# Moving the FFN hidden-block division and rescale of the FP4 quantiser from GpSimd to VectorE in the kernel's tail

A Trainium2 kernel in raw Bass, reviewed for correctness before it was run.

## The reference

~~~python
import numpy as np
import jax
import jax.numpy as jnp
def _softmax(x, axis=-1):
    return jax.nn.softmax(x, axis=axis)
def _gelu(x):
    return jax.nn.gelu(x, approximate=True)
def _silu(x):
    return jax.nn.silu(x)
def _sigmoid(x):
    return jax.nn.sigmoid(x)
def _layernorm(x, axis=-1, eps=1e-05):
    m = jnp.mean(x, axis=axis, keepdims=True)
    v = jnp.var(x, axis=axis, keepdims=True)
    return (x - m) / jnp.sqrt(v + eps)
def _scatter_add(tgt, idx, src, axis=0):
    return tgt.at[idx].add(src)
def _segment_sum(src, seg, n):
    return jax.ops.segment_sum(src, seg, n)
kernel_name = 'mk_seq_preln_d1_jaxref_r8_5925ab'
def setup_inputs(seed: int=0):
    np.random.seed(seed)
    _w = jnp.asarray
    def _L0_attn_setup():
        import jax, jax.numpy as jnp
        import numpy as np
        DIM = 128
        HEADS = 16
        DIM_HEAD = 64
        INNER = HEADS * DIM_HEAD
        key = jax.random.key(seed)
        kx, kqkv, kwo, kbo = jax.random.split(key, 4)
        x = jax.random.normal(kx, (4, 256, DIM), dtype=jnp.float32)
        w_qkv = jax.random.normal(kqkv, (DIM, 3 * INNER), dtype=jnp.float32) * (1.0 / np.sqrt(DIM))
        w_out = jax.random.normal(kwo, (INNER, DIM), dtype=jnp.float32) * (1.0 / np.sqrt(INNER))
        b_out = jax.random.normal(kbo, (DIM,), dtype=jnp.float32) * 0.01
        return {'x': x, 'w_qkv': w_qkv, 'w_out': w_out, 'b_out': b_out}
    _L0_attn_in = _L0_attn_setup()
    def _L0_ffn_setup():
        import jax, jax.numpy as jnp
        import numpy as np
        BLOCK = 16
        _GRID = jnp.array([0.0, 0.5, 1.0, 1.5, 2.0, 3.0, 4.0, 6.0], dtype=jnp.float32)
        _MID = jnp.array([0.25, 0.75, 1.25, 1.75, 2.5, 3.5, 5.0], dtype=jnp.float32)
        def fp4_quant_dequant(x):
            shape = x.shape
            xb = x.reshape(shape[:-1] + (shape[-1] // BLOCK, BLOCK))
            scale = jnp.max(jnp.abs(xb), axis=-1, keepdims=True) / 6.0
            scale = jnp.maximum(scale, jnp.float32(1e-12))
            xn = xb / scale
            idx = jnp.searchsorted(_MID, jnp.abs(xn))
            q = _GRID[idx] * jnp.sign(xn) * scale
            return q.reshape(shape)
        def fp4_linear(x, w):
            xq = fp4_quant_dequant(x)
            wq = fp4_quant_dequant(w)
            return jnp.einsum('bsk,nk->bsn', xq, wq)
        key = jax.random.key(seed)
        k1, k2, k3, k4 = jax.random.split(key, 4)
        H, I = (128, 352)
        x = jax.random.normal(k1, (4, 512, H), dtype=jnp.float32)
        w_gate = jax.random.normal(k2, (I, H), dtype=jnp.float32) * 0.02
        w_up = jax.random.normal(k3, (I, H), dtype=jnp.float32) * 0.02
        w_down = jax.random.normal(k4, (H, I), dtype=jnp.float32) * 0.02
        return {'x': x, 'w_gate': w_gate, 'w_up': w_up, 'w_down': w_down}
    _L0_ffn_in = _L0_ffn_setup()
    _d = {'L0_attn_x': _L0_attn_in['x'], 'L0_attn_w_qkv': _L0_attn_in['w_qkv'], 'L0_attn_w_out': _L0_attn_in['w_out'], 'L0_attn_b_out': _L0_attn_in['b_out'], 'L0_ffn_w_gate': _L0_ffn_in['w_gate'], 'L0_ffn_w_up': _L0_ffn_in['w_up'], 'L0_ffn_w_down': _L0_ffn_in['w_down']}
    _x0 = _d['L0_attn_x']
    _d['L0_attn_x'] = jax.random.normal(jax.random.fold_in(jax.random.key(seed), 1), (1, 2048, 128), dtype=_x0.dtype)
    del _x0
    return _d
def reference(L0_attn_x, L0_attn_w_qkv, L0_attn_w_out, L0_attn_b_out, L0_ffn_w_gate, L0_ffn_w_up, L0_ffn_w_down):
    def _L0_attn_ref(x, w_qkv, w_out, b_out):
        import jax, jax.numpy as jnp
        import numpy as np
        DIM = 128
        HEADS = 16
        DIM_HEAD = 64
        INNER = HEADS * DIM_HEAD
        b, n, _ = x.shape
        scale = 1.0 / np.sqrt(DIM_HEAD)
        qkv = x @ w_qkv
        q, k, v = jnp.split(qkv, 3, axis=-1)
        reshape = lambda z: z.reshape(b, n, HEADS, DIM_HEAD).transpose(0, 2, 1, 3)
        q, k, v = (reshape(q), reshape(k), reshape(v))
        sim = jnp.einsum('bhid,bhjd->bhij', q, k) * scale
        attn = jax.nn.softmax(sim, axis=-1)
        out = jnp.einsum('bhij,bhjd->bhid', attn, v)
        out = out.transpose(0, 2, 1, 3).reshape(b, n, INNER)
        return out @ w_out + b_out
    def _L0_ffn_ref(x, w_gate, w_up, w_down):
        import jax, jax.numpy as jnp
        import numpy as np
        BLOCK = 16
        _GRID = jnp.array([0.0, 0.5, 1.0, 1.5, 2.0, 3.0, 4.0, 6.0], dtype=jnp.float32)
        _MID = jnp.array([0.25, 0.75, 1.25, 1.75, 2.5, 3.5, 5.0], dtype=jnp.float32)
        def fp4_quant_dequant(x):
            shape = x.shape
            xb = x.reshape(shape[:-1] + (shape[-1] // BLOCK, BLOCK))
            scale = jnp.max(jnp.abs(xb), axis=-1, keepdims=True) / 6.0
            scale = jnp.maximum(scale, jnp.float32(1e-12))
            xn = xb / scale
            idx = jnp.searchsorted(_MID, jnp.abs(xn))
            q = _GRID[idx] * jnp.sign(xn) * scale
            return q.reshape(shape)
        def fp4_linear(x, w):
            xq = fp4_quant_dequant(x)
            wq = fp4_quant_dequant(w)
            return jnp.einsum('bsk,nk->bsn', xq, wq)
        gate = fp4_linear(x, w_gate)
        y = fp4_linear(x, w_up)
        h = jax.nn.silu(gate) * y
        return fp4_linear(h, w_down)
    x = L0_attn_x
    x = x + _L0_attn_ref(_layernorm(x, axis=-1), L0_attn_w_qkv, L0_attn_w_out, L0_attn_b_out)
    x = x + _L0_ffn_ref(_layernorm(x, axis=-1), L0_ffn_w_gate, L0_ffn_w_up, L0_ffn_w_down)
    return x
_drawn_inputs = setup_inputs
def setup_inputs(seed=0):
    import zlib
    import numpy as np
    out = dict(_drawn_inputs(seed))
    spreads = {}
    factors = {'L0_attn_b_out': 5.528,
     'L0_ffn_w_gate': 5.535,
     'L0_ffn_w_up': 5.282,
     'L0_ffn_w_down': 5.296}
    for name, (base, spread) in spreads.items():
        noise = np.random.default_rng([zlib.crc32(name.encode()), seed]).standard_normal(out[name].shape)
        drawn = base * np.exp(spread * noise) if base else spread * noise
        out[name] = jnp.asarray(drawn.astype(out[name].dtype))
    for name, factor in factors.items():
        out[name] = (out[name] * factor).astype(out[name].dtype)
    return out
~~~

## The kernel before

This version passed the check below.

Parts that the change does not touch are left out, as marked.

~~~python
from contextlib import ExitStack
import numpy as np
import concourse.bass as bass
from concourse import mybir
F32 = mybir.dt.float32
F32R = mybir.dt.float32r
BF16 = mybir.dt.bfloat16
I32 = mybir.dt.int32
ACT = mybir.ActivationFunctionType
ALU = mybir.AluOpType
AX = mybir.AxisListType
P = 128
N = 2048
DIM = 128
HEADS = 16
DH = 64
FF = 352
BLOCK = 16
EPS = 1e-5
SCALE = DH ** -0.5
PAIRS = HEADS // 2
QC = 512
CHUNKS = N // QC
TQ = QC // P
STEPS = N // P
BODY = 2 * CHUNKS
UNITS = PAIRS * CHUNKS
ITERS = UNITS // BODY
HALF = QC // 2
GROUPS_MX = CHUNKS // 2
ITEMS = GROUPS_MX * TQ
MAX_STEPS = 2 * ITEMS
AHEAD = 4
MAX_LAND = 128
SLOTS = 2 * ITEMS
LOWEST = -3.0e38
P_BUFS = 4
Q_BUFS = 4
POOL_TILES = 13
POOL_ADDS = POOL_TILES - 1
DVE_ADDS = STEPS - POOL_TILES - 1
END_POOL = list(range(0, STEPS - 2, 2))
END_DVE = [t for t in range(STEPS) if t not in END_POOL]
K_AT, RAW_AT, DEN_AT, Q_AT, PROJ_AT, V_AT = 1, 3, 5, 9, 11, (13, 15)
MISC_AT = {K_AT: "K", RAW_AT: "raw", DEN_AT: "den", Q_AT: "Q", PROJ_AT: "proj", V_AT[0]: "V0", V_AT[1]: "V1"}
INVERT_AT = {DEN_AT: (0, 1), DEN_AT + 1: (2,), DEN_AT + 2: (3,)}
BACK = 2
V_TILES = TQ // 2
START = 1
ZEROED = 3
WEIGHTS_AT = {6: {RAW_AT: "gate", V_AT[0]: "up"}, 7: {RAW_AT: "down"}}
PRO_KQ = CHUNKS + 2
FF_TILES = [(0, 128), (128, 128), (256, 96)]
GROUPS = N // (TQ * P)
PRO_MM = ([("Q", 0), ("T", 0), ("T", 1), ("raw", 0), ("raw", 1), ("K", 0), ("K", 1), ("T", 2), ("T", 3), ("max", 0), ("max", 1),
           ("K", 2), ("K", 3), ("Q", 1)]
          + [step for s in range(2, MAX_STEPS + 2) for step in (("max", s), ("V", s - 2))] + [("max", s) for s in range(MAX_STEPS + 2, MAX_STEPS + AHEAD)])
PRO_BANK = {("Q", 0): 0, ("K", 0): 1, ("K", 1): 2, ("K", 2): 3, ("K", 3): 0, ("Q", 1): 1, ("raw", 0): 4, ("raw", 1): 5,
            ("T", 0): 6, ("T", 1): 7, ("T", 2): 6, ("T", 3): 7, ("V", 0): 2, ("V", 1): 3, ("V", 2): 0, ("V", 3): 2}
PRO_MADE = [step for step in PRO_MM if step[0] in ("Q", "K", "raw")]
PRO_HI = [step for step in PRO_MM if step[0] in ("Q", "K")]
TILE_DONE = {MAX_STEPS - 2 * (TQ - 1 - t): t for t in range(TQ)}
PRO_NEED = {0: ("K", 1), MAX_STEPS // 2: ("K", 3), MAX_STEPS: ("Q", 1)}
PRO_DVE = ([("T", 0), ("T", 1), ("lo", ("Q", 0)), ("lo", ("K", 0)), ("lo", ("K", 1)), ("T", 2), ("T", 3),
            ("max", 1), ("lo", ("K", 2)), ("max", 2), ("lo", ("K", 3)), ("max", 3), ("lo", ("Q", 1))]
           + [step for s in range(4, MAX_STEPS + AHEAD) for step in [("max", s)] + ([("neg", TILE_DONE[s])] if s in TILE_DONE else [])])
PRO_LO = [n for what, n in PRO_DVE if what == "lo"]
PRO_AFTER = {("K", 0): ("Q", 0), ("K", 3): ("Q", 0), ("Q", 1): ("K", 0), ("V", 0): ("K", 1), ("V", 1): ("K", 2), ("V", 2): ("K", 3)}
XHAT_DVE = N // P // 2
WX = 6 * DIM + FF
QUANTS = [("w", 0), ("x", 0), ("x", 1), ("x", 2), ("x", 3), ("h", 0), ("h", 1), ("h", 2), ("h", 3)]
EARLY = 4
PE_ORDER = ([("T", 0), ("T", 1), ("gu", 0), ("gu", 1), ("proj", 0), ("T", 2)] + [("gu", k) for k in range(2, 12)]
            + [("T", 3), ("gu", 12), ("gu", 13), ("ht", 0), ("gu", 14), ("ht", 1), ("down", 0), ("gu", 15)]
            + [step for k in range(2, 16) for step in (("ht", k), ("down", k - 1))] + [("down", 15)])
ACT_ORDER = ([("T", 0), ("T", 1), ("silu", 0), ("silu", 1), ("T", 2), ("sign", 4), ("abs", 4)]
             + [("silu", k) for k in range(2, 6)] + [("sign", 5), ("silu", 6), ("abs", 5), ("silu", 7)]
             + [("silu", 8), ("silu", 9), ("sign", 6), ("silu", 10), ("abs", 6), ("silu", 11)]
             + [("T", 3), ("silu", 12), ("silu", 13), ("ht", 0), ("sign", 7), ("silu", 14), ("ht", 1), ("silu", 15)]
             + [("abs", 7), ("ht", 2), ("sign", 8), ("ht", 3), ("abs", 8)] + [("ht", k) for k in range(4, 16)])
POOL_ORDER = [("times", 3), ("over", 4), ("over", 5), ("times", 4), ("over", 6), ("times", 5), ("over", 7),
              ("times", 6), ("over", 8), ("times", 7), ("times", 8)]
SPLIT = 2.0 ** 22 + 1
BELOW = 1 - 2.0 ** -24
def pro_pair(s):
    return s % 2 if s < MAX_STEPS + 2 else 0
def skipped(name, w, last):
    return last and ((name in ("raw", "K", "V0", "V1") and w >= CHUNKS) or (name == "Q" and w >= BODY - 2))
def misc_at(w, last):
    uses = {j: name for j, name in MISC_AT.items() if not skipped(name, w, last)}
    if last:
        uses |= WEIGHTS_AT.get(w, {})
    return dict(sorted(uses.items()))
def misc_no(it, w, name, last):
    order = [(v, n) for v in range(BODY) for n in misc_at(v, last).values()]
    if last:
        order += [(BODY, "den"), (BODY, "proj")]
    return it * (BODY * len(MISC_AT)) + order.index((w, name))
def misc_before(it, w, last):
    return it * (BODY * len(MISC_AT)) + sum(len(misc_at(v, last)) for v in range(w))
def kq_no(it, w, name, last):
    order = [(v, n) for v in range(BODY) for n in ("K", "Q") if not skipped(n, v, last)]
    return it * (BODY * 2) + PRO_KQ + order.index((w, name)) + 1
def v_no(it, w, half, last):
    order = [(v, n) for v in range(BODY) for n in range(2) if not skipped(f"V{n}", v, last)]
    return it * (BODY * 2) + order.index((w, half)) + 1
def block_kernel(nc, x_in, w_qkv, w_out, b_out, w_gate, w_up, w_down, out):
    ctx = ExitStack()
    with ctx:
        def sb(name, shape, dt=F32, stack=ctx):
            return stack.enter_context(nc.sbuf_tensor(name, shape, dt))
        def sem(name):
            return ctx.enter_context(nc.semaphore(name))
        y = sb("y", [P, N // P, DIM])
        xhat_hi = sb("xhat_hi", [P, N], F32R)
        xhat_lo = sb("xhat_lo", [P, N], F32R)
        ident = sb("ident", [P, P])
        wx = sb("wx", [P, WX])
        wgu_t = sb("wgu_t", [P, 2 * FF])
        wd_t = sb("wd_t", [P, 3, DIM])
        stats = sb("stats", [P, N // P, 6])
        mv = sb("mv", [P, N // P, 2])
        root = sb("root", [P, 3, N // P])
        shift = sb("shift", [P, N // P])
        amax = sb("amax", [P, TQ * FF // BLOCK])
        bscale = sb("bscale", [P, 3, TQ * FF // BLOCK])
        binv = sb("binv", [P, 3, TQ * FF // BLOCK])
        NX, NH = TQ * DIM, TQ * FF
        steps = ExitStack()
        dx_hi = sb("dx_hi", [P, N], F32R, steps)
        dx_lo = sb("dx_lo", [P, N], F32R, steps)
        steps.close()
        xq = sb("xq", [P, N])
        fx = sb("fx", [P, NX])
        scaled, split = [sb("scaled0", [P, NH])], [sb("split0", [P, NH])]
        sign, grid = [sb("sign0", [P, NH], BF16)], [sb("grid0", [P, NH], BF16)]
        attn = ExitStack()
        k_hi, k_lo, k_raw, vv = [], [], [], []
        for i in range(2):
            k_hi.append(sb(f"k_hi{i}", [P, N], F32R, attn))
            k_lo.append(sb(f"k_lo{i}", [P, N], F32R, attn))
            k_raw.append(sb(f"k_raw{i}", [P, CHUNKS * HALF], F32R, attn))
            vv.append(sb(f"vv{i}", [P, STEPS, P], F32, attn))
        q_hi = [sb(f"q_hi{i}", [P, QC], F32R, attn) for i in range(Q_BUFS)]
        q_lo = [sb(f"q_lo{i}", [P, QC], F32R, attn) for i in range(Q_BUFS)]
        mrow = sb("mrow", [P, QC], F32R, attn)
        rise = sb("rise", [P, 2, QC], F32, attn)
        turn = sb("turn", [1, 2], F32, attn)
        summed = sb("summed", [P, 2, QC], BF16, attn)
        ones_r = sb("ones_r", [P, P], F32R, attn)
        probs = sb("probs", [P, P_BUFS, 2, QC], F32, attn)
        acc_pool = sb("acc_pool", [P, 2, 2, QC], F32, attn)
        acc_dve = sb("acc_dve", [P, 2, 2, QC], F32, attn)
        o_raw = sb("o_raw", [P, 2, QC], F32, attn)
# ... lines 155 to 167 left out
        attn.close()
        scaled.append(sb("scaled1", [P, NH]))
        split.append(sb("split1", [P, NH]))
        sign.append(sb("sign1", [P, NH], BF16))
        grid.append(sb("grid1", [P, NH], BF16))
        xq_t = sb("xq_t", [P, N])
        hh = sb("hh", [P, 2, NH])
# ... lines 175 to 177 left out
        s_ps = ctx.enter_context(nc.psum_tensor("s_ps", [P, 2, 2, QC], F32))
        mx_ps = ctx.enter_context(nc.psum_tensor("mx_ps", [P, 2, QC], F32))
        o_ps = ctx.enter_context(nc.psum_tensor("o_ps", [P, QC], F32))
        misc_ps = ctx.enter_context(nc.psum_tensor("misc_ps", [P, QC], F32))
# ... lines 182 to 227 left out
        mrow_landed = sem("mrow_landed")
        f_scale = sem("f_scale")
        f_div = sem("f_div")
        f_sign = sem("f_sign")
        f_abs = sem("f_abs")
        f_grid = sem("f_grid")
        f_quant = sem("f_quant")
        f_xt = sem("f_xt")
        f_xt_copied = sem("f_xt_copied")
        f_gu = sem("f_gu")
        f_silu = sem("f_silu")
        f_h = sem("f_h")
        f_ht = sem("f_ht")
        f_ht_copied = sem("f_ht_copied")
        f_down = sem("f_down")
# ... lines 243 to 271 left out
        def runs(last, u, s):
            return not last or u < BODY or (u == BODY and s == 0)
        def by_block(a):
            return a.rearrange("p (b e) -> p b e", e=BLOCK)
        def each_block(a, n):
            return a.unsqueeze(2).to_broadcast([P, n, BLOCK])
        def quantised(n):
            kind, g = QUANTS[n]
            if kind == "w":
                return wx[:, :], wx[:, :], WX
            if kind == "x":
                return fx[:, :], xq[:, g * NX:(g + 1) * NX], NX
            return hh[:, g % 2, :], hq[:, g % 2, :], NH
        def buf(n):
            return n % 2 if n >= EARLY else 0
        def before(n):
            return max((m for m in range(n) if buf(m) == buf(n)), default=None)
        def mx_bank(h, pair=0):
            return banks[4 + 2 * pair + h]
# ... lines 291 to 337 left out
        def _(pool):
# ... lines 339 to 373 left out
            def over_scale(n):
                src, _dst, width = quantised(n)
                nb = width // BLOCK
                pool.wait_ge(f_scale, n + 1)
                if before(n) is not None:
                    pool.wait_ge(f_grid, before(n) + 1)
                pool.tensor_tensor(by_block(scaled[buf(n)][:, 0:width]), by_block(src),
                                   each_block(binv[:, n % 3, 0:nb], nb), ALU.mult).then_inc(f_div, 1)
            def times_scale(n):
                kind, g = QUANTS[n]
                _src, dst, width = quantised(n)
                nb = width // BLOCK
                pool.wait_ge(f_grid, n + 1)
                if kind == "h" and g >= 2:
                    pool.wait_ge(f_ht, TQ * (g - 1))
                pool.tensor_tensor(by_block(dst), by_block(grid[buf(n)][:, 0:width]),
                                   each_block(bscale[:, n % 3, 0:nb], nb), ALU.mult).then_inc(f_quant, 1)
            def body(it, last):
                for w in range(BODY):
# ... lines 393 to 413 left out
            body(ITERS - 1, True)
            for what, n in POOL_ORDER:
                over_scale(n) if what == "over" else times_scale(n)
        @block.scalar
        def _(act):
# ... lines 419 to 468 left out
            def signs(n):
                src, _dst, width = quantised(n)
                act.wait_ge(f_scale, n + 1)
                if before(n) is not None:
                    act.wait_ge(f_grid, before(n) + 1)
                act.activation(sign[buf(n)][:, 0:width], src, ACT.Sign).then_inc(f_sign, 1)
            def sizes(n):
                width = quantised(n)[2]
                act.wait_ge(f_div, n + 1)
                act.activation(scaled[buf(n)][:, 0:width], scaled[buf(n)][:, 0:width], ACT.Abs, scale=BELOW) \
                    .then_inc(f_abs, 1)
            def weights_t(name):
# ... lines 481 to 525 left out
            for what, n in ACT_ORDER:
# ... lines 527 to 538 left out
                else:
                    act.wait_ge(f_ht, n + 1)
                    if n >= 2:
                        act.wait_ge(f_down, n - 1)
# ... lines 543 to 547 left out
        def _(dve):
            step = [0]
            def inc(ins):
                step[0] += 1
                ins.then_inc(dve_step, 1)
            def settle():
                dve.wait_ge(dve_step, step[0])
            def moments(tiles):
                for t in tiles:
                    inc(dve.bn_stats(stats[:, t, :], y[:, t, :]))
                spreads(tiles)
            def spreads(tiles):
                settle()
                for t in tiles:
                    inc(dve.bn_aggr(mv[:, t, :], stats[:, t, :]))
                settle()
                inc(dve.tensor_scalar(root[:, 0, tiles[0]:tiles[-1] + 1], mv[:, tiles[0]:tiles[-1] + 1, 1],
                                      EPS, None, ALU.add))
            def inverse_root(tiles):
                v, r, a = (root[:, i, tiles[0]:tiles[-1] + 1] for i in range(3))
                settle()
                inc(dve.tensor_scalar(a.bitcast(I32), v.bitcast(I32), 1, None, ALU.logical_shift_right))
                settle()
                inc(dve.tensor_scalar(r.bitcast(I32), a.bitcast(I32), -1.0, float(0x5F3759DF), ALU.mult, ALU.add))
                for _ in range(3):
                    settle()
                    inc(dve.scalar_tensor_tensor(a, v, -0.5, r, ALU.mult, ALU.mult))
                    settle()
                    inc(dve.tensor_tensor(a, a, r, ALU.mult))
                    settle()
                    inc(dve.scalar_tensor_tensor(r, a, 1.5, r, ALU.add, ALU.mult))
            def normalised(tiles, dst, ready=None):
                settle()
                for i, t in enumerate(tiles):
                    ins = dve.tensor_scalar(dst[:, i * DIM:(i + 1) * DIM], y[:, t, :], mv[:, t, 0:1],
                                            root[:, 1, t:t + 1], ALU.subtract, ALU.mult)
                    if ready is None:
                        inc(ins)
                    else:
                        ins.then_inc(ready, 1)
            def grid_step(n, k):
                width = quantised(n)[2]
                a, c, g = scaled[buf(n)][:, 0:width], split[buf(n)][:, 0:width], grid[buf(n)][:, 0:width]
                if k == 0:
                    dve.wait_ge(f_abs, n + 1)
                    inc(dve.tensor_scalar(c, a, SPLIT, SPLIT, ALU.mult, ALU.max))
                elif k == 1:
                    settle()
                    inc(dve.tensor_tensor(a, c, a, ALU.subtract))
                elif k == 2:
                    settle()
                    if before(n) is not None:
                        dve.wait_ge(f_quant, before(n) + 1)
                    inc(dve.tensor_tensor(g, c, a, ALU.subtract))
                else:
                    settle()
                    dve.wait_ge(f_sign, n + 1)
                    dve.tensor_tensor(g, g, sign[buf(n)][:, 0:width], ALU.mult).then_inc(f_grid, 1)
            def grid_value(n):
                for k in range(4):
                    grid_step(n, k)
            def block_scales(n):
                src, _dst, width = quantised(n)
                nb, b = width // BLOCK, n % 3
                if n >= 3:
                    dve.wait_ge(f_quant, n - 2)
                settle()
                inc(dve.tensor_reduce(amax[:, 0:nb], by_block(src), AX.X, ALU.max, apply_absolute_value=True))
                settle()
                inc(dve.tensor_scalar(bscale[:, b, 0:nb], amax[:, 0:nb], 1.0 / 6.0, 1e-12, ALU.mult, ALU.max))
                settle()
                dve.reciprocal(binv[:, b, 0:nb], bscale[:, b, 0:nb]).then_inc(f_scale, 1)
            def quant_x(g):
                tiles = range(g * TQ, (g + 1) * TQ)
                moments(tiles)
                inverse_root(tiles)
                normalised(tiles, fx)
                block_scales(QUANTS.index(("x", g)))
            def k_low(i, c, ps):
                cols = slice(c * QC, (c + 1) * QC)
                return dve.tensor_tensor(k_lo[i][:, cols], ps, k_hi[i][:, cols].bitcast(F32), ALU.subtract)
            def q_low(i, ps):
                return dve.tensor_tensor(q_lo[i][:, :], ps, q_hi[i][:, :].bitcast(F32), ALU.subtract)
            def max_slot(s, count, pair=0):
                h, i = (0, s // 2) if s % 2 else (1, (s // 2 - 1) % ITEMS)
                slot = i // TQ * 2 * TQ + h * TQ + i % TQ
                dve.wait_ge(mx_ready, count + 1)
                dve.wait_ge(mx_rise, count)
                dve.memset(turn[0:1, s % 2:s % 2 + 1], 0.0)
                dve.tensor_tensor_reduce(summed[:, s % 2, :], mx_bank(h, pair), rise[:, h, :], 1.0, LOWEST, ALU.add, ALU.max,
                                         part_max[:, slot:slot + 1]).then_inc(mx_free, 1)
            def neg_maximum(t, count, no, landed=None):
                dve.wait_ge(mx_free, count)
                if landed is not None:
                    dve.wait_ge(mrow_landed, landed)
                dve.tensor_reduce(neg_max[:, :].rearrange("p (h t) -> p h t", t=TQ)[:, :, t],
                                  part_max[:, :].rearrange("p (k h t) -> p h t k", k=GROUPS_MX, t=TQ)[:, :, t, :],
                                  AX.X, ALU.max, negate=True).then_inc(negmax_ready, 1)
                dve.wait_ge(negmax_ready, no)
            def invert(it, w, last, t):
                cols = slice(t * P, (t + 1) * P)
                dve.wait_ge(misc_ready, misc_no(it, w, "den", last) + 1)
                ins = dve.reciprocal(rden[:, cols], misc_ps[:, cols])
                if t == TQ - 1:
                    ins.then_inc(misc_free, 1)
            def normalise(it, w, last):
                dve.wait_ge(misc_free, misc_no(it, w, "den", last) + START + 1)
                dve.wait_ge(o_copied, at(it, 1, w, 1))
                dve.tensor_tensor(o_norm[:, :], o_raw[:, (w - 1) % 2, :], rden[:, :], ALU.mult).then_inc(o_normed, 1)
            def add_projection(it, w, last):
                c = (w - 1) % CHUNKS
                yc = y[:, c * TQ:(c + 1) * TQ, :]
                dve.wait_ge(misc_ready, misc_no(it, w, "proj", last) + 1)
                dve.tensor_tensor(yc, yc, misc_ps[:, :].rearrange("p (t d) -> p t d", t=TQ), ALU.add) \
                    .then_inc(misc_free, 1)
            def add_values(it, w, last, half):
                first = w % CHUNKS * TQ + half * V_TILES
                parts = misc_ps[:, :].rearrange("p (t f d) -> p t f d", f=2, d=P)
                dve.wait_ge(misc_ready, misc_no(it, w, f"V{half}", last) + 1)
                tiles = vv[1 - par(w)][:, first:first + V_TILES, :]
                dve.tensor_copy(tiles, parts[:, :, 0, :]).then_inc(v_copied, 1)
                dve.wait_ge(v_copied, v_no(it, w, half, last))
                dve.tensor_tensor(tiles, tiles, parts[:, :, 1, :], ALU.add).then_inc(misc_free, 1)
            def split_weights(i, count):
                dve.wait_ge(wqkv_high, count)
                dve.tensor_tensor(wqkv_lo[i][:, :, :], wqkv[:, :, :], wqkv_hi[i][:, :, :].bitcast(F32), ALU.subtract) \
                    .then_inc(wqkv_split, 1)
            for g in range(GROUPS):
                dve.wait_ge(x_loaded[g], 16)
                for t in range(g * TQ, (g + 1) * TQ):
                    inc(dve.bn_stats(stats[:, t, :], y[:, t, :]))
            spreads(range(N // P))
            inverse_root(range(N // P))
            settle()
            dve.scalar_tensor_tensor(shift[:, :], mv[:, :, 0], -1.0, root[:, 1, :], ALU.mult, ALU.mult).then_inc(shift_ready, 1)
            normalised(range(XHAT_DVE), xhat, xhat_ready)
            split_weights(0, 1)
            for g in range(CHUNKS):
                cols = slice(g * QC, (g + 1) * QC)
                dve.wait_ge(xt_high, g + 1)
                dve.tensor_tensor(xhat_lo[:, cols], banks[g], xhat_hi[:, cols].bitcast(F32), ALU.subtract) \
                    .then_inc(xt_split, 1)
            dve.sem_inc(den_acc, START)
            dve.sem_inc(o_normed, START + 1)
            dve.sem_inc(misc_free, START)
# ... lines 693 to 710 left out
            def body(it, last):
                for w in range(BODY):
                    sums = acc_dve[:, w % 2, :, :]
                    for j in range(STEPS):
# ... lines 715 to 724 left out
                        done = TILE_DONE.get(j + AHEAD)
                        if done is not None and runs(last, u, s):
                            neg_maximum(done, max_no(it, w, j) + 1, at(it, TQ, w, TQ + done + 1),
                                        at(it, MAX_LAND, w, MAX_LAND) if done == 0 else None)
                        if j == K_AT and not skipped("K", w, last):
                            dve.wait_ge(hi_done, kq_no(it, w, "K", last))
                            k_low(1 - par(w), w % CHUNKS, misc_ps[:, :]).then_inc(misc_free, 1)
                        for t in INVERT_AT.get(j, ()):
                            invert(it, w, last, t)
                        if j == DEN_AT + 3:
                            normalise(it, w, last)
                        if j == Q_AT and not skipped("Q", w, last):
                            dve.wait_ge(hi_done, kq_no(it, w, "Q", last))
                            q_low((w + 2) % Q_BUFS, misc_ps[:, :]).then_inc(misc_free, 1)
                        if j == PROJ_AT:
                            add_projection(it, w, last)
                        if j in V_AT and not skipped(MISC_AT[j], w, last):
                            add_values(it, w, last, V_AT.index(j))
                        if w % CHUNKS == 2 and j == 3 and not last:
                            split_weights(par(w), it * 2 + w // CHUNKS + 3)
                        if last and w == CHUNKS and j == PROJ_AT + 3:
                            dve.wait_ge(ffw_loaded, 80)
                            block_scales(0)
                        if last and w > CHUNKS:
                            tiles = range((w - CHUNKS - 1) * TQ, (w - CHUNKS) * TQ)
                            if 3 <= j <= 6:
                                grid_step(w - CHUNKS - 1, j - 3)
                            if j == PROJ_AT + 1:
                                dve.wait_ge(misc_free, misc_no(it, w, "proj", last) + START + 1)
                                moments(tiles)
                            if j == PROJ_AT + 2:
                                inverse_root(tiles)
                            if j == PROJ_AT + 3:
                                normalised(tiles, fx)
                            if j == PROJ_AT + 4:
                                block_scales(w - CHUNKS)
                        if last and w == BODY - 1:
                            continue
                        if j == POOL_TILES + 1:
                            dve.wait_ge(p_ready, after(it, STEPS, w, j + 1))
                            dve.tensor_tensor(sums, probs[:, (j - 1) % P_BUFS, :, :], probs[:, j % P_BUFS, :, :],
                                              ALU.add).then_inc(dve_adds, 1)
                        if j > POOL_TILES + 1:
                            dve.wait_ge(p_ready, after(it, STEPS, w, j + 1))
                            dve.wait_ge(dve_adds, at(it, DVE_ADDS, w, j - POOL_TILES - 1 + DVE_ADDS))
                            dve.tensor_tensor(sums, sums, probs[:, j % P_BUFS, :, :], ALU.add).then_inc(dve_adds, 1)
            with dve.Fori(0, ITERS - 1) as it:
                body(it, False)
            body(ITERS - 1, True)
            for t in range(TQ):
                invert(ITERS - 1, BODY, True, t)
            normalise(ITERS - 1, BODY, True)
            def hidden(k):
                g = k // TQ
                if g >= 2 and k % TQ == 0:
                    dve.wait_ge(f_div, QUANTS.index(("h", g - 2)) + 1)
                    dve.wait_ge(f_sign, QUANTS.index(("h", g - 2)) + 1)
                dve.wait_ge(f_silu, k + 1)
                dve.tensor_tensor(hh[:, g % 2, (k % TQ) * FF:(k % TQ + 1) * FF], silu[:, k % 2, :],
                                  banks[2 * (k % 2) + 1][:, 0:FF], ALU.mult).then_inc(f_h, 1)
            def finish(g):
                yg = y[:, g * TQ:(g + 1) * TQ, :]
                dve.wait_ge(f_down, TQ * (g + 1))
                dve.tensor_tensor(yg, yg, banks[7].rearrange("p (t d) -> p t d", t=TQ), ALU.add).then_inc(f_out, 1)
            grid_value(EARLY - 1)
            add_projection(ITERS - 1, BODY, True)
            dve.wait_ge(misc_free, misc_no(ITERS - 1, BODY, "proj", True) + START + 1)
            quant_x(GROUPS - 1)
            for g in range(GROUPS):
                h = QUANTS.index(("h", g))
                for k in range(TQ):
                    hidden(TQ * g + k)
                    if g:
                        grid_step(h - 2, k)
                dve.wait_ge(f_h, TQ * (g + 1))
                block_scales(h)
            finish(0)
            grid_value(h - 1)
            finish(1)
            grid_value(h)
            finish(2)
            finish(3)
        @block.tensor
        def _(pe):
            def project(ps, i, part, c, hi, lo):
                cols = slice(c * QC, (c + 1) * QC)
                pe.matmul(ps, wqkv_hi[i][:, part, :], hi[:, cols], start=True, stop=False)
                pe.matmul(ps, wqkv_lo[i][:, part, :], hi[:, cols], start=False, stop=False)
                return pe.matmul(ps, wqkv_hi[i][:, part, :], lo[:, cols], start=False, stop=True)
            def project_raw(ps, i, c):
                return pe.matmul(ps, wqkv_hi[i][:, 1, :], xhat_hi[:, c * QC:c * QC + HALF], start=True, stop=True)
            def project_v_tile(ps, i, c, t):
                rows = slice((c * TQ + t) * P, (c * TQ + t + 1) * P)
                dst = ps[:, t * P:(t + 1) * P]
                pe.matmul(dst, xhat_hi[:, rows], wqkv_hi[i][:, 2, :], start=True, stop=False)
                pe.matmul(dst, xhat_hi[:, rows], wqkv_lo[i][:, 2, :], start=False, stop=False)
                return pe.matmul(dst, xhat_lo[:, rows], wqkv_hi[i][:, 2, :], start=False, stop=True)
            def project_v(ps, i, c, half):
                for n in range(V_TILES):
                    t = c * TQ + half * V_TILES + n
                    rows = slice(t * P, (t + 1) * P)
                    both = ps[:, 2 * n * P:2 * (n + 1) * P]
                    pe.matmul(both.rearrange("p (f d) -> p f d", f=2), xhat_hi[:, rows], wqkv_parts[i][:, :, 2, :], start=True,
                              stop=False, skip_group_check=True)
                    ins = pe.matmul(both[:, 0:P], xhat_lo[:, rows], wqkv_hi[i][:, 2, :], start=False, stop=True,
                                    skip_group_check=True)
                return ins
            def scores(buf, i, q, j):
                keys = slice(j * P, (j + 1) * P)
                parts = [(k_hi[i][:, keys], q_hi[q]), (k_hi[i][:, keys], q_lo[q]), (k_lo[i][:, keys], q_hi[q])]
                for n, (stationary, moving) in enumerate(parts):
                    for h in range(2):
                        rows = slice(DH * h, DH * (h + 1))
                        ins = pe.matmul(s_ps[:, buf, h, :], stationary[rows, :], moving[rows, :],
                                        start=(n == 0 and j < BACK), stop=(n == 2 and j >= BACK), skip_group_check=True)
                return ins
            def maximum(buf):
                for h in range(2):
                    rows = slice(DH * h, DH * (h + 1))
                    ins = pe.matmul(s_ps[:, buf, h, :], ones_r[rows, :], mrow[rows, :], start=False, stop=True,
                                    skip_group_check=True)
                return ins
            def base(h, i, k, q, pair):
                rows, (g, t) = slice(DH * h, DH * (h + 1)), divmod(i, TQ)
                return pe.matmul(mx_bank(h, pair), q_hi[q][rows, t * P:(t + 1) * P], k_raw[k][rows, g * QC:(g + 1) * QC],
                                 start=True, stop=True)
            def step_up(h, i, k, q, pair):
                rows, (g, t) = slice(DH * h, DH * (h + 1)), divmod(i, TQ)
                moving = k_hi[k][rows, :].rearrange("p (c f n) -> p c f n", f=2, n=HALF)[:, 2 * g:2 * g + 2, 1, :]
                return pe.matmul(mx_bank(h, pair).rearrange("p (c n) -> p c n", n=HALF), q_hi[q][rows, t * P:(t + 1) * P],
                                 moving, start=True, stop=True)
            def max_step(s, k, q, k_before, q_before, pair=0, first=False, final=False):
                i = s // 2
                if s % 2:
                    base(0, i, k, q, pair)
                    ins = step_up(1, i, k, q, pair)
                else:
                    if not final:
                        ins = step_up(0, i, k, q, pair)
                    if not first:
                        ins = base(1, i - 1, k, q, pair) if i else base(1, ITEMS - 1, k_before, q_before, pair)
                ins.then_inc(mx_ready, 1)
            pe.wait_ge(const_ready, 2)
            for g in range(CHUNKS):
                if g < CHUNKS // 2:
                    pe.wait_ge(xhat_ready, TQ * (g + 1))
                else:
                    pe.wait_ge(xhat_more, TQ * (g - CHUNKS // 2 + 1))
                for t in range(TQ):
                    row = (g * TQ + t) * DIM
                    ins = pe.transpose(banks[g][:, t * P:(t + 1) * P], xhat[:, row:row + DIM], ident[:, :])
                ins.then_inc(xt_ready, 1)
# ... lines 877 to 931 left out
            def misc(name, it, w, last):
# ... lines 933 to 949 left out
                elif name in ("gate", "up"):
                    pe.wait_ge(f_quant, 1)
                    for i, (row, rows) in enumerate(FF_TILES):
                        col = (i if name == "gate" else 3 + i) * DIM
# ... lines 954 to 1027 left out
            def transpose_h(k, g):
                if k >= 2:
                    pe.wait_ge(f_ht_copied, k - 1)
                for i, (col, rows) in enumerate(FF_TILES):
                    start = (k % TQ) * FF + col
                    ins = pe.transpose(banks[5 + k % 2][0:rows, i * P:(i + 1) * P], hq[:, g % 2, start:start + rows],
                                       ident[:, :])
                ins.then_inc(f_ht, 1)
            def down(k):
                pe.wait_ge(f_ht_copied, k + 1)
# ... lines 1038 to 1041 left out
            for what, n in PE_ORDER:
                if what == "T":
                    pe.wait_ge(f_quant, QUANTS.index(("x", n)) + 1)
                    if n:
                        pe.wait_ge(f_xt_copied, n)
# ... lines 1047 to 1060 left out
                elif what == "ht":
                    pe.wait_ge(f_quant, QUANTS.index(("h", n // TQ)) + 1)
                    transpose_h(n, n // TQ)
                else:
# ... lines 1065 to 1069 left out
_INS = ["L0_attn_x", "L0_attn_w_qkv", "L0_attn_w_out", "L0_attn_b_out", "L0_ffn_w_gate", "L0_ffn_w_up",
        "L0_ffn_w_down"]
def kernel(**inputs):
# ... lines 1073 to 1076 left out
    for name in _INS:
        a = np.ascontiguousarray(inputs[name])
        arrays[f"in_{name}"] = a
        args.append(nc.dram_tensor(f"in_{name}", a.shape, mybir.dt.from_np(a.dtype), kind="ExternalInput").ap())
    out = nc.dram_tensor("out", (1, N, DIM), F32, kind="ExternalOutput").ap()
# ... lines 1082 to 1084 left out
~~~

## The change

In the feed-forward tail, GpSimd ran the per-block multiply by the inverse scale and the final multiply by the scale for all four hidden quantisations. The change moves both steps for the `("h", g)` items to VectorE, as `divided` and `multiplied`, placed next to the scale and grid steps already on that engine. In the tail GpSimd keeps only steps of the last two activation items (`times 3`, `over 4`, `times 4`). The aim is to drop cross-engine round trips and GpSimd's slower two-input elementwise work from the critical tail, with the same semaphore protocol.

~~~diff
--- before.py
+++ after.py
@@ -77,10 +77,9 @@
              + [("silu", k) for k in range(2, 6)] + [("sign", 5), ("silu", 6), ("abs", 5), ("silu", 7)]
              + [("silu", 8), ("silu", 9), ("sign", 6), ("silu", 10), ("abs", 6), ("silu", 11)]
              + [("T", 3), ("silu", 12), ("silu", 13), ("ht", 0), ("sign", 7), ("silu", 14), ("ht", 1), ("silu", 15)]
              + [("abs", 7), ("ht", 2), ("sign", 8), ("ht", 3), ("abs", 8)] + [("ht", k) for k in range(4, 16)])
-POOL_ORDER = [("times", 3), ("over", 4), ("over", 5), ("times", 4), ("over", 6), ("times", 5), ("over", 7),
-              ("times", 6), ("over", 8), ("times", 7), ("times", 8)]
+POOL_ORDER = [("times", 3), ("over", 4), ("times", 4)]
 SPLIT = 2.0 ** 22 + 1
 BELOW = 1 - 2.0 ** -24
 def pro_pair(s):
     return s % 2 if s < MAX_STEPS + 2 else 0
@@ -616,8 +615,24 @@
                 settle()
                 inc(dve.tensor_scalar(bscale[:, b, 0:nb], amax[:, 0:nb], 1.0 / 6.0, 1e-12, ALU.mult, ALU.max))
                 settle()
                 dve.reciprocal(binv[:, b, 0:nb], bscale[:, b, 0:nb]).then_inc(f_scale, 1)
+            def divided(n):
+                src, _dst, width = quantised(n)
+                nb = width // BLOCK
+                dve.wait_ge(f_scale, n + 1)
+                if before(n) is not None:
+                    dve.wait_ge(f_grid, before(n) + 1)
+                dve.tensor_tensor(by_block(scaled[buf(n)][:, 0:width]), by_block(src), each_block(binv[:, n % 3, 0:nb], nb),
+                                  ALU.mult).then_inc(f_div, 1)
+            def multiplied(n):
+                g, (_src, dst, width) = QUANTS[n][1], quantised(n)
+                nb = width // BLOCK
+                dve.wait_ge(f_grid, n + 1)
+                if g >= 2:
+                    dve.wait_ge(f_ht, TQ * (g - 1))
+                dve.tensor_tensor(by_block(dst), by_block(grid[buf(n)][:, 0:width]), each_block(bscale[:, n % 3, 0:nb], nb),
+                                  ALU.mult).then_inc(f_quant, 1)
             def quant_x(g):
                 tiles = range(g * TQ, (g + 1) * TQ)
                 moments(tiles)
                 inverse_root(tiles)
@@ -795,14 +810,17 @@
                 for k in range(TQ):
                     hidden(TQ * g + k)
                     if g:
                         grid_step(h - 2, k)
+                if g >= 2:
+                    multiplied(h - 2)
                 dve.wait_ge(f_h, TQ * (g + 1))
                 block_scales(h)
-            finish(0)
-            grid_value(h - 1)
-            finish(1)
-            grid_value(h)
+                divided(h)
+            for n in (h - 1, h):
+                grid_value(n)
+                multiplied(n)
+                finish(n - h + 1)
             finish(2)
             finish(3)
         @block.tensor
         def _(pe):
~~~

## The check

The check is the build for the chip, then a run in the instruction-level simulator with its race detector on. The run must end, and the outputs must be finite and agree with the reference within bounds. The ways it can end:

A. it passes
B. a data race: two accesses to the same memory (SBUF, PSUM or DRAM) that nothing orders, a PSUM bank conflict among them
C. a semaphore race: a wait that different increments can meet, or an increment or clear that is not ordered with a wait and can change what the wait sees
D. deadlock or hang: instructions wait on each other for ever, whether the build finds the cycle, the simulator stops, or the run times out
E. NaN or inf turns up in an output or on the way
F. wrong values: finite, but they differ from the reference by more than the check allows
G. a read of memory that was never written or still holds another tile's data, or an access out of bounds
H. the build refuses the kernel: no space, an operand or instruction that the hardware rules do not allow, or a check of the builder such as low-precision accumulation
I. the chip stops the program with an error

## The review, before the run

**Numbering.** `QUANTS` gives w=0, x0..x3=1..4 and h0..h3=5..8. Buffers are `buf(4)=0, buf(5)=1, buf(6)=0, buf(7)=1, buf(8)=0`. So `before(4)=3`, `before(5)=None`, `before(6)=4`, `before(7)=5` and `before(8)=6`.

Two semaphores that only GpSimd raised in the shown code now have two producers. GpSimd raises `f_div` and `f_quant` to 5 (items 0..4), and VectorE raises them from 5 to 9. Every wait still uses absolute counts such as `n + 1`. That is sound only if GpSimd's fifth increment is ordered before VectorE's first on each semaphore.

**`f_div`: ordered.**
- `divided(5)` follows `hidden(0..3)`, which wait for `f_silu` up to 4.
- In `ACT_ORDER`, `("abs", 4)` precedes `("silu", 2)`, and `sizes(4)` waits `f_div >= 5`.
- The chain is therefore over(4) on GpSimd, ScalarE's wait, silu 2, `hidden(2)`, `divided(5)`.

**`f_quant`: least trust.**
- `multiplied(5)` runs in trip g=2, after `hidden(8..11)` and `grid_step(5, 0..3)`.
- Its own waits are `f_grid >= 6`, which VectorE itself raises, and no `f_ht` wait since its g is 0.
- GpSimd's `times_scale(4)` starts once `f_grid >= 5`, raised at the end of trip g=1.
- Something between those points must make VectorE observe times(4). The candidates are:
  - `block_scales(6)` waits only `f_quant >= 4`, which is times(3).
  - `divided(6)` waits `f_scale >= 7` and `f_grid >= 5`, both raised by VectorE.
  - `hidden(8)` waits `f_div >= 6` and `f_sign >= 6`, neither of which depends on times(4).
  - `hidden(8..11)` wait `f_silu` up to 12. In `ACT_ORDER` silu 11 comes before `("T", 3)`, and in `PE_ORDER` gu 11 comes before `("T", 3)`. The first PE wait for count 5 is thus downstream of neither.
  - `grid_step(5, 2)` has no `f_quant` wait, because `before(5)` is None.
- The first VectorE wait for `f_quant >= 5` is in `block_scales(7)`, after `multiplied(5)` has been issued.

The fifth and sixth increments of `f_quant` therefore come from two unordered engines. TensorE's `pe.wait_ge(f_quant, QUANTS.index(("x", n)) + 1)` for T3 wants 5, meaning xq group 3 is written. Four GpSimd increments plus `multiplied(5)` also make 5.

The same ambiguity weakens `block_scales(7)`, which rewrites `bscale[:, 1]` that times(4) reads. It also weakens `grid_step(6, 2)`, which rewrites `grid[0]` that times(4) reads. In practice times(4) handles only 512 elements and should finish long before, so values would probably come out right. A detector that follows order rather than timing should object. The old single in-order GpSimd stream did not have this problem.

**Other checks, found safe.**
- Same-engine reads: `divided` waits `f_scale, n + 1` for its reciprocal, and `f_h` was waited before `block_scales(h)`. `multiplied` waits `f_grid, n + 1`.
- `scaled` reuse: `divided(6..8)` wait `f_grid` at 5, 6 and 7.
- `hh` reuse: `hidden` waits `f_div` and `f_sign` for h(g-2).
- `hq` reuse: `multiplied(7)` waits `f_ht >= 4` and `multiplied(8)` waits `f_ht >= 8`.
- `bscale`/`binv` slot 2: `block_scales(8)` waits `f_quant >= 6`, so `multiplied(5)` is done.
- Deadlock: ht 0 needs count 6, given in g=2. ht 4 needs 7, given in g=3. `finish(0)` needs down 3, which follows ht 4, so it is reachable. `multiplied(8)` needs ht 7, reachable after `finish(0)` frees bank 7. ht 8 and ht 12 need 8 and 9, issued before `finish(1)` and `finish(2)`.
- Counts end at 9 for both `f_div` and `f_quant`, and each item is handled once.
- Operands: the same shapes and dtypes as on GpSimd, all in SBUF from partition 0. The Trainium skill's VectorE page restricts two SBUF inputs in different quadrants, which does not arise here. No new storage is allocated.
- Numerics: the same multiplies in the same order.

Chances: A 12%, B 8%, C 75%, D 2%, E 0.5%, F 1%, G 0.5%, H 0.5%, I 0.5%.

Forecast: C.

## The result

The version failed with a semaphore race.

~~~text
SemaphoreRace: DVE (I-6863) increments semaphore 154:f_quant from 5 to 6 and is not ordered after PE (I-11772)'s wait for it >= 5, which can be met by Pool (I-1474) (incremented it to 5) and also by this update: on hardware the wait may pass after either.
~~~

## The repair

A later version passed the same check. Against the failing version:

~~~diff
--- before.py
+++ after.py
@@ -614,26 +614,28 @@
                 inc(dve.tensor_reduce(amax[:, 0:nb], by_block(src), AX.X, ALU.max, apply_absolute_value=True))
                 settle()
                 inc(dve.tensor_scalar(bscale[:, b, 0:nb], amax[:, 0:nb], 1.0 / 6.0, 1e-12, ALU.mult, ALU.max))
                 settle()
                 dve.reciprocal(binv[:, b, 0:nb], bscale[:, b, 0:nb]).then_inc(f_scale, 1)
             def divided(n):
                 src, _dst, width = quantised(n)
                 nb = width // BLOCK
                 dve.wait_ge(f_scale, n + 1)
+                dve.wait_ge(f_div, n)
                 if before(n) is not None:
                     dve.wait_ge(f_grid, before(n) + 1)
                 dve.tensor_tensor(by_block(scaled[buf(n)][:, 0:width]), by_block(src), each_block(binv[:, n % 3, 0:nb], nb),
                                   ALU.mult).then_inc(f_div, 1)
             def multiplied(n):
                 g, (_src, dst, width) = QUANTS[n][1], quantised(n)
                 nb = width // BLOCK
                 dve.wait_ge(f_grid, n + 1)
+                dve.wait_ge(f_quant, n)
                 if g >= 2:
                     dve.wait_ge(f_ht, TQ * (g - 1))
                 dve.tensor_tensor(by_block(dst), by_block(grid[buf(n)][:, 0:width]), each_block(bscale[:, n % 3, 0:nb], nb),
                                   ALU.mult).then_inc(f_quant, 1)
             def quant_x(g):
                 tiles = range(g * TQ, (g + 1) * TQ)
                 moments(tiles)
                 inverse_root(tiles)
                 normalised(tiles, fx)
~~~

## Which parts matter

Each of these was run through the same check:

- only the part of the repair at lines 623 to 623 (from `if before(n) is not None:`) of the failing version: failed with a semaphore race, as before
- only the part of the repair at lines 631 to 631 (from `if g >= 2:`) of the failing version: passed the check

## Why

**The fault.** Before the change, all of the hidden-item increments of `f_quant` came from GpSimd. After it, GpSimd ends with `POOL_ORDER = [("times", 3), ("over", 4), ("times", 4)]` and VectorE raises the same semaphore in `multiplied`. By the numbering in `QUANTS` (w=0, x0..x3=1..4, h0..h3=5..8), GpSimd's `times_scale(4)` should make the count 5. VectorE's `multiplied(5)` should make it 6. Waits elsewhere read the count as "items 0 to n are done".

Nothing in the failing version makes VectorE wait for GpSimd's fifth increment before it adds its own.

- `times_scale(4)` starts once `f_grid` reaches 5. VectorE raises that in trip g=1, where h=6, through `grid_step(4, 3)`.
- `multiplied(5)` is issued in trip g=2, where h=7. Its only wait is `dve.wait_ge(f_grid, n + 1)`, which VectorE itself satisfies; the `f_ht` wait under `if g >= 2:` does not apply to h0.
- Earlier VectorE waits on `f_quant` are too low or absent. `block_scales(6)` asks for 4, and `grid_step(5, 2)` has no wait because `before(5)` is None. `block_scales(7)` asks for 5, but it follows `multiplied(5)`.
- `hidden(11)` needs silu 11 and gu 11. In `ACT_ORDER` and `PE_ORDER` both stand before `("T", 3)`, so VectorE does not follow TensorE's wait either.

TensorE's `pe.wait_ge(f_quant, QUANTS.index(("x", n)) + 1)` asks for 5 at n=3. Four GpSimd increments plus `times_scale(4)` meet it, and so do the same four plus `multiplied(5)`. In the simulated order GpSimd came first, so VectorE's update went "from 5 to 6". The detector still objects, because that update is not ordered after the wait and could have met it.

Matching I-11772 to T3, I-6863 to `multiplied(5)` and I-1474 to `times_scale(4)` follows from the count values in the message and the lines shown. Some TensorE lines and GpSimd's earlier increments are left out.

**The repair.** The line that matters is `dve.wait_ge(f_quant, n)` in `multiplied`. For n=5, VectorE now waits until the count is 5 before it can add. Until then only GpSimd can have raised it, so 5 again means that item 4 is finished. For n=6 to 8 the wait is on VectorE's own previous increment. The run with this line alone passed.

This cures the fault and does not merely quiet the check: the wait adds the missing edge from `times_scale(4)` to `multiplied(5)`. TensorE's wait for 5, `block_scales(7)` and `grid_step(6, 2)`, which waits on `before(6) + 1` = 5, all regain a single meaning.

`dve.wait_ge(f_div, n)` in `divided` has nothing to do with the failure. The run with it alone failed as before, and the check passes without it. The order on `f_div` already exists: `sizes(4)` waits `f_div` for 5, `("abs", 4)` precedes `("silu", 2)` in `ACT_ORDER`, and `hidden(2)` waits for that silu before `divided(5)`.

**Not settled.** The message names one wait. Whether the detector would also have reported the VectorE waits for 5 is not shown.

## On a chip

It could do harm: if GpSimd's `times_scale(4)` ran late, TensorE could pass its wait for 5 on VectorE's increment and transpose group 3 of `xq` before it is written, giving wrong values. The Trainium skill's architecture overview says the engines run in parallel and synchronise only through semaphores, and the code printed here shows no other edge. GpSimd did come first in the simulated run, so the harm would depend on timing; no chip run is shown.

## The review in hindsight

The review was right. The deciding step was to treat `f_div` and `f_quant` separately and ask, for each, what makes VectorE observe GpSimd's fifth increment before adding its own. For `f_quant` it listed most of the VectorE waits on the way to `multiplied(5)` (not the `f_abs` wait in `grid_step(5, 0)`, which does not depend on `times_scale(4)` either) and found "The first VectorE wait for `f_quant >= 5` is in `block_scales(7)`, after `multiplied(5)` has been issued." It then named TensorE's T3 wait for 5, which fits the tool's message.

Its `f_div` chain through `abs 4` and `silu 2` is borne out: the check passes without the repair's `f_div` wait.

One sentence is badly put: "The first PE wait for count 5 is thus downstream of neither." T3 does come after gu 11 on TensorE. What the orders show is that `multiplied(5)`, reached through `hidden(11)`, is not downstream of T3.

## What to carry to other kernels

When part of a sequence moves to another engine, a counting semaphore that had one in-order producer can end up with two. At the hand-over, find the wait, or chain of waits, that makes the new producer follow the old producer's last increment before its own first; a wait that comes only after that increment does not help. Do this for each semaphore separately, since here one was already ordered through a third engine and the other was not. In this kernel, waiting for count n before raising it to n + 1 restored the missing edge, because only the old producer raises the count as far as the hand-over; check that this holds before using the same wait elsewhere.
